# Graph layer: normalised gather, edge sums per node, MLP and residual

A Trainium2 kernel in Tile, and a series of changes to it. Each change is traced through the code, then its result is given.

The kernel normalises node features, sums source features and edge features over each destination node, and passes the sums through a two-layer MLP with a residual. The main loop runs 322 steps, 14 to a block, over 23 blocks of 252 columns. `unpack` and the turns decode packed edge words into `kq` and `kv`, VectorE makes FP8 one-hots from them, `count` multiplies these into per-window counts in `ring`, and `products` multiplies the counts by `h2` in a `pv` PSUM bank for `add_products` to move into `agg`. Edge features in `feat` tiles and the last groups of edges take separate paths, and inputs that break the layout's limits go to a slower path under `tc.If(odd > 0)`. The Python loop fixes the step at which each piece is traced, and slots of small pools pass from tile to tile as their readers finish.

## The inputs

The reference program's inputs, by name, type and shape:

~~~text
x: float32 [6250, 64]
src: int32 [206250]
dst: int32 [206250]
edge_attr_64: float32 [206250, 64]
L0_gnn_W1: float32 [64, 128]
L0_gnn_b1: float32 [128]
L0_gnn_W2: float32 [128, 64]
L0_gnn_b2: float32 [64]
~~~

## The kernel

This version passes the check below. Parts that the changes do not touch are left out, as marked.

~~~python
from contextlib import ExitStack
import concourse.bass as bass
import concourse.tile as tile
from concourse import mybir
from concourse.bass import ds
from concourse.masks import make_identity
from concourse._compat import with_exitstack
F32 = mybir.dt.float32
BF16 = mybir.dt.bfloat16
I32 = mybir.dt.int32
I16 = mybir.dt.int16
U8 = mybir.dt.uint8
F8 = mybir.dt.float8e5
F32R = mybir.dt.float32r
AF = mybir.ActivationFunctionType
OP = mybir.AluOpType
AX = mybir.AxisListType
PSUM = bass.MemoryType.PSUM
P = 128
N = 6250
E = 206250
D = 64
HID = 128
EPS = 1e-5
NP = 126
J = 8
G = -(-E // (P * J))
GN = 256
GB = 2
W = 42
CN = 42
JQ = 4
JP = 3
CT = JQ * JP
CE = CT * P
CQ = JP * P
QS = (0, 9, 20, 24)
WQ = 18
QP = 32
assert WQ <= QP and JQ * QP == 128 and QS[-1] + WQ == CN
WR = 64
WR_BITS = 6
ACOLS = N + W + WR
GP = 18
GA = G - GP
EA = GA * P * J
JL = 4
assert (E - (G - 1) * P * J) <= P * JL and J % JL == 0
HI = 49
LO_BITS = 7
DST_BITS = 13
V = 3
SLOTS = 127
NX = 14
BT = 84
BN = V * BT
NW = 23
SB = 3
ST = 6
STEPS = BT // ST
FRESH = 10
SC = ST * V
TURNS = (2, 8, 12)
TURN = ((0, "k"), (1, "0"), (2, "1"), (2, "v"), (3, "p"))
SPLITS = (7, 8, 9)
CLEARS = (61, 47, 33, 19, 14)
SECOND = (6, 7, 8, 9, 10, 11, 15)
PART = (0, 0, 9, 9, 19, 19, 29, 29, 39, 39, HI)
CHUNKS = ((4, 7), (10, 11), (12, 13))
FIRST_CHUNKS = ((7, 7), (10, 10), (13, 13))
LAST_CHUNKS = ((3, 3), (7, 7), (10, 10))
TAKE = 0
PLACE = 3
GROUPS = (1, 7)
LAST_GROUPS = (1, 5, 9, 12)
LAYERS = {10: 2, 6: 1}
LAST = 0
MORE = V * LAST
assert NW % 2 or not MORE
PAIR = 2 * ST
WPC = 64
TILES = NW * BT + LAST
NWIN = TILES - NX
NS = NWIN * V
IC = -(-NWIN // P)
PC = -(-IC // 2)
FAR = 16383
NC = NS // CN
CV = CN // V
assert NC * CN == NS and BN % CN == 0 and CV * V == CN and NX == CV
RC = P // JQ
NT = -(-NC // RC)
L1 = 256
NR = GN * P * J // L1 // P
Q1 = 64
QA = Q1 + P
assert Q1 % 32 == 0 and Q1 + 96 <= GA < QA
DUMP = N + 2
A8 = 8
WS = 4
WL = 2
WE = 4
MARK = 0x4300
DIGIT_BITS = 0x4200
ONE = 0x3c
TOP = 0x60
HOTS = 2
EB = 36
HT = 18
R = 7 * EB
assert EB % HT == 0 and HT % ST == 0 and 32 * WS == P and 32 * WL >= HI and STEPS % 2 == 0 and FRESH % 2 == 0
HEAD_US = 1.7
STEP_US = 1.04
GATHER_US = 2.0
WORDS_US = 1.7
LAND_US = 4.0
NEED_P = N - 31 * GP - 6
OPENING_US = 8.0
@with_exitstack
def gnn_kernel(ctx: ExitStack, tc: tile.TileContext, x, src_t, dst_t, dst_g, edge, w1, b1, w2, b2, out):
    nc = tc.nc
    start = [b * BN - (NX * V if b > SB else 0) for b in range(NW + 1)] + [NS] * (MORE > 0)
    while start[-1] < N:
        start.append(min(start[-1] + BN, N))
    NB = len(start) - 1
    pairs = [(start[b + 1] - start[b]) // 2 for b in range(NB)]
    assert max(pairs) == NP and 2 * sum(pairs) == N and start[NW] + MORE == NS
    def nodes(b):
        return start[b + 1] - start[b] + (MORE if b == NW - 1 else 0)
    def columns_of_block(b):
        return BN + (MORE if b == NW - 1 else 0)
    def block_of(n):
        b = min(n // STEPS, NW - 1)
        return b, n - b * STEPS
    consts = ctx.enter_context(tc.tile_pool(name="consts", bufs=1))
    dram = ctx.enter_context(tc.tile_pool(name="dram", bufs=1, space=bass.MemoryType.DRAM))
    ps = ctx.enter_context(tc.tile_pool(name="ps", bufs=2, space=PSUM))
    work = ctx.enter_context(tc.tile_pool(name="work", bufs=2))
    small = ctx.enter_context(tc.tile_pool(name="small", bufs=1))
    table = dram.tile([HI * P, D], F32, name="table")
    packed = dram.tile([QA * P * J, 1], I32, name="packed")
    packed_1 = dram.tile([(Q1 + 1) * P * J, 1], I32, name="packed_1")
    agg = consts.tile([P, ACOLS], F32, name="sums")
    h2 = consts.tile([P, HI, 2 * D], F32R, name="h2")
    kq = consts.tile([P, 2, R, 2, 2], BF16, name="kq")
    kv = consts.tile([P, R, 2, 2], BF16, name="kv")
    hotb = consts.tile([P, HOTS, HT, (WS + WL) * A8], I32, name="hotb")
    late = ctx.enter_context(tc.tile_pool(name="late", bufs=1))
    pools = [tc.tile_pool(name=n, bufs=1, reuse_waits="tile") for n in ("lists", "other")]
# ... lines 150 to 152 left out
    firsts_i = small.tile([P, NR], I32, name="firsts_i")
    nc.sync.dma_start(firsts_i.unsqueeze(2), dst_g.rearrange("q h (r k) -> q (h r) k", k=L1)[:, :, 0:1])
    src = pr.tile([P, GA * J], I32, name="src")
    dstn = pr.tile([P, 2, P * J], I32, name="dstn")
# ... lines 157 to 159 left out
    firstp_i = small.tile([1, GP + GA % 2], I32, name="firstp_i")
    nc.scalar.dma_start(firstp_i.rearrange("o (q h k) -> o q h k", h=2, k=1),
                        dst_g[GA // 2:G // 2, :, 0:1].unsqueeze(0))
    xl = consts.tile([P, HI, D], F32, tag="x", name="xl")
    nc.gpsimd.memset(xl[:, HI - 1, :], 0.0)
    thirds = [(0, 16), (16, 32), (32, HI)]
    def load_x(k, queue):
        h0, h1 = thirds[k]
        h1 = min(h1, HI - 1)
        queue.dma_start(xl[:, h0:h1, :], x[h0 * P:h1 * P, :].rearrange("(h l) d -> l h d", l=P))
# ... lines 170 to 172 left out
    zero = small.tile([P, 1], F32, name="zero")
    nc.vector.memset(zero, 0.0)
    starts = small.tile([1, NT * RC], F32, name="starts")
    nc.vector.memset(starts, 0.0)
    ones = consts.tile([P, P], F32, name="ones")
    nc.vector.memset(ones, 1.0)
    onesb = small.tile([P, P], BF16, name="onesb")
    nc.vector.memset(onesb, 1.0)
    minus = small.tile([P, P], BF16, name="minus")
# ... lines 182 to 185 left out
    root = small.tile([P, 1], F32, name="root")
    nc.scalar.activation(root, zero, AF.Sqrt)
    HW = V * P
    iota_hw = small.tile([P, IC + 1], F32, name="iota_hw")
    nc.gpsimd.iota(iota_hw, pattern=[[HW, IC + 1]], base=0, channel_multiplier=0,
                   allow_small_or_imprecise_dtypes=True)
    iota_v = pr.tile([P, P], F32, name="iota_v")
    nc.gpsimd.iota(iota_v, pattern=[[V, P]], base=-HW, channel_multiplier=0,
                   allow_small_or_imprecise_dtypes=True)
    nfirst = small.tile([P, IC], F32, name="nfirst")
    nc.gpsimd.iota(nfirst, pattern=[[HW, IC]], base=0, channel_multiplier=V,
                   allow_small_or_imprecise_dtypes=True)
    shift = consts.tile([P, 2 * P], F32, name="shift")
# ... lines 199 to 201 left out
    iota = consts.tile([P, WR], F32, name="iota")
    nc.gpsimd.iota(iota, pattern=[[1, WR]], base=0, channel_multiplier=0,
                   allow_small_or_imprecise_dtypes=True)
    iota_a = consts.tile([P, A8], BF16, name="iota_a")
    nc.gpsimd.iota(iota_a, pattern=[[4, A8]], base=P, channel_multiplier=0,
                   allow_small_or_imprecise_dtypes=True)
    iota_w = consts.tile([P, WE], BF16, name="iota_w")
    nc.gpsimd.iota(iota_w, pattern=[[1, WE]], base=P, channel_multiplier=0,
                   allow_small_or_imprecise_dtypes=True)
    edge_w = small.tile([P, 4], F32, name="edge_w")
    for k, of in enumerate((1.0 - W, 0.5, WQ - 0.5)):
        nc.gpsimd.memset(edge_w[:, k:k + 1], of)
    needed = small.tile([1, GP], F32, name="needed")
    nc.gpsimd.iota(needed, pattern=[[31, GP]], base=NEED_P, channel_multiplier=0,
                   allow_small_or_imprecise_dtypes=True)
    begins_i = pr.tile([P, NC], I32, name="begins_i")
    nc.gpsimd.iota(begins_i, pattern=[[CV, NC]], base=P, channel_multiplier=-1)
    row_e = small.tile([1, JQ], F32, name="row_e")
    nc.gpsimd.iota(row_e, pattern=[[CQ, JQ]], base=0, channel_multiplier=0, allow_small_or_imprecise_dtypes=True)
    row_n = small.tile([1, RC, JQ], F32, name="row_n")
# ... lines 222 to 224 left out
    iota_q = small.tile([P, CQ], I16, name="iota_q")
    nc.gpsimd.iota(iota_q, pattern=[[CN, CQ]], base=CN - 1, channel_multiplier=0)
    select = consts.tile([P, W], F32, name="select")
# ... lines 228 to 234 left out
    below = small.tile([P, P], BF16, name="below")
    nc.gpsimd.affine_select(below, onesb, pattern=[[1, P]], compare_op=OP.is_gt, fill=0.0,
                            base=0, channel_multiplier=-1)
    srcl = pr.tile([P, 2, P, J], I32, name="srcl")
# ... lines 239 to 243 left out
    inside = small.tile([P, PC + 1], F32, name="inside")
    nc.vector.memset(inside, 0.0)
    bank = ps.tile([P, 512], F32, name="bank", bufs=1)
    nc.vector.memset(bank, 0.0)
    begins = small.tile([P, NC], F32, name="begins")
    nc.vector.tensor_scalar(begins_i, begins_i, P - 1, None, op0=OP.bitwise_and)
    nc.vector.tensor_scalar(begins, begins_i, 0, None, op0=OP.is_equal)
    identb = consts.tile([P, P], BF16, name="identb")
    nc.vector.tensor_copy(identb, ident)
    firsts = small.tile([P, NR], F32, name="firsts")
    nc.vector.tensor_copy(firsts, firsts_i)
    from_hw = pr.tile([P, NR, IC + 1], BF16, name="from_hw")
    nc.vector.tensor_tensor(from_hw, firsts.unsqueeze(2).to_broadcast([P, NR, IC + 1]),
                            iota_hw.unsqueeze(1).to_broadcast([P, NR, IC + 1]), op=OP.is_ge)
    n_hw = small.tile([P, NR], F32, name="n_hw")
    nc.vector.tensor_reduce(n_hw, from_hw, AX.X, OP.add)
    rest = small.tile([P, NR], F32, name="rest")
    nc.vector.scalar_tensor_tensor(rest, n_hw, -float(HW), firsts, op0=OP.mult, op1=OP.add)
    in_hw = pr.tile([P, NR, IC], BF16, name="in_hw")
    nc.vector.tensor_tensor(in_hw, from_hw[:, :, :IC], from_hw[:, :, 1:], op=OP.subtract)
    less = pr.tile([P, NR, P], BF16, tag="less", name="less")
    nc.vector.tensor_tensor(less, rest.unsqueeze(2).to_broadcast([P, NR, P]),
                            iota_v.unsqueeze(1).to_broadcast([P, NR, P]), op=OP.is_lt)
    pf = ps.tile([P, IC], F32, tag="po", name="pf", bufs=1)
# ... lines 268 to 270 left out
    row = small.tile([P, IC], F32, name="row")
    nc.vector.tensor_scalar(row, pf, float(P * NR - 1), 0.0, op0=OP.add, op1=OP.max)
    row_i = small.tile([P, IC], I32, name="row_i")
    nc.vector.tensor_copy(row_i, row)
    middle = small.tile([P, IC], F32, name="middle")
    nc.vector.tensor_scalar(middle, row, float(L1), float(L1 // 2), op0=OP.mult, op1=OP.add)
    nhalf = small.tile([P, IC], F32, name="nhalf")
    nc.vector.tensor_scalar(nhalf, nfirst, -1.0, 0.5, op0=OP.mult, op1=OP.add)
    def gather(rows, source, index, op=OP.bypass):
        nc.gpsimd.indirect_dma_start(out=rows, out_offset=None, in_=source,
                                     in_offset=bass.IndirectOffsetOnAxis(ap=index, axis=0), compute_op=op)
    limit = small.tile([P, IC], F32, name="limit")
    nc.gpsimd.memset(limit[:, :4], float(Q1 * P * J))
    nc.gpsimd.memset(limit[:, 4:], float(EA))
    first = small.tile([P, IC, 2], F32, name="first")
    first_i = small.tile([P, IC], I32, name="first_i")
    rows_of = {}
    def fetch_row(i):
        at = rows_at + i * L1 if i < 11 else squares_at + (i - 11) * L1
        rows_of[i] = agg[:, at:at + L1].bitcast(I32)
        gather(rows_of[i], dst_g.rearrange("q h (r k) -> (q h r) k", k=L1), row_i[:, i:i + 1])
    def seek(i0, n):
        for i in range(i0, i0 + n):
            nc.scalar.activation(agg[:, junk_at:junk_at + L1 // 2].bitcast(BF16), rows_of[i], AF.Sign,
                                 bias=nhalf[:, i:i + 1], accum_out=first[:, i, 1:2])
    def place(i0, n):
        to = first[:, i0:i0 + n, 0]
        nc.vector.scalar_tensor_tensor(to, first[:, i0:i0 + n, 1], -0.5, middle[:, i0:i0 + n],
                                       op0=OP.mult, op1=OP.add)
        nc.vector.tensor_tensor(first_i[:, i0:i0 + n], to, limit[:, i0:i0 + n], op=OP.min)
    rel = consts.tile([P, NT * RC, JQ, JP], BF16, name="rel")
    dst_p = consts.tile([P, GP, J], I32, name="dst_p")
    rel_p = dst_p.bitcast(F32)
    base_i = consts.tile([1, GP], I32, name="base_i")
    row2 = small.tile([P, GP], F32, name="row2")
    starts_i = small.tile([1, NC], I32, name="starts_i")
    cols = small.tile([P, NT + 1], F32, name="cols")
    cols_i = small.tile([P, NT], I32, name="cols_i")
    known = {}
    def chunk_starts(c0, c1, tag="po", bufs=1):
        px = ps.tile([P, GN], F32, tag=tag, name="pstart", bufs=bufs)
# ... lines 312 to 315 left out
        known["s", c0] = px
    def chunk_rows(c0, c1):
        px = known.pop(("s", c0))
        s = starts[:, c0:c1]
        nc.vector.tensor_scalar(s, px[:1, :c1 - c0], float(G * P * J - CE), None, op0=OP.min)
        nc.vector.tensor_copy(starts_i[:, c0:c1], s)
    def chunk_quarters(t0, t1):
        n = (t1 - t0) * RC
        assert n <= JP * RC
        quarters = late.tile([P, JP * RC, JQ], F32, tag="dstq", bufs=2, name="quarters")[0:1, :n]
# ... lines 326 to 328 left out
    def chunk_columns(t0, t1, tag="po", bufs=1):
        px = ps.tile([P, NT + 1], F32, tag=tag, name="pcols", bufs=bufs)
# ... lines 331 to 337 left out
    def chunk_index(t0, t1):
        px = known.pop(("t", t0))
        nc.vector.tensor_copy(cols_i[:, t0:t1], px[:, t0:t1])
        nc.vector.tensor_scalar(cols[:, t0:t1], px[:, t0:t1], -float(CN), float(CN * EA), op0=OP.mult, op1=OP.add)
        if t0 == 0:
            nc.vector.tensor_copy(cols[:, NT:], px[:, NT:])
    pvs = {}
    dsts = {}
    def fetch_dst(t):
        dsts[t] = late.tile([P, CQ], I32, tag="dstq", bufs=2, name="dstq")
        gather(dsts[t], dst_g.rearrange("q h (k o) -> (q h k) o", o=1), cols_i[:, t:t + 1])
    def chunk_nodes(t):
        dst = dsts.pop(t)
        relq = dst.bitcast(F32)
        nc.vector.tensor_scalar(relq, dst, cols[:, NT:], float(CN * RC * t), op0=OP.subtract, op1=OP.subtract)
        nc.vector.scalar_tensor_tensor(relq, iota_q, cols[:, t:t + 1], relq, op0=OP.subtract, op1=OP.max)
        known["n", t] = relq
    def chunk_turn(t):
        relq = known.pop(("n", t)).rearrange("r (p k) -> r k p", k=JP)
        pt = ps.tile([P, JP, P], F32, tag="po", name="pdst", bufs=1)
# ... lines 358 to 371 left out
    def load_chunk(u, k):
# ... lines 373 to 380 left out
        if k < n:
            feats[u][k] = work.tile([P, CT, D], F32, name="feat", bufs=4)
            nc.sync.dma_start(feats[u][k].rearrange("p (q k) d -> p q (k d)", q=JQ),
                              edge[ds(first_edges[u][k], CE), :].rearrange("(q p k) d -> p q (k d)", p=P, k=JP))
    def load(u):
        for k in range(GB):
            load_chunk(u, k)
    hot_of = {}
    by_node = {}
    def chunk_hot(u):
        _, c, n, _ = units[u]
        hot_of[u] = work.tile([P, GB, CT, WQ], F32, tag="hotf", name="hotf")
# ... lines 393 to 406 left out
    def take_sums(b):
        n = sum(units[u][2] for u in of_block[b]) * D
        by_node[b] = spare["by_node"]
        nc.scalar.activation(by_node[b][:, :n], bank[:, :n], AF.Copy)
    def ring_runs(b, a, z):
        if b % 2 == 0:
            return [(a, z, a)]
        own = FRESH * SC
        runs = [(0, own, BN), (own, BN, own), (BN, BN + MORE, own - MORE)]
        return [(max(a, u), min(z, v), c + max(a, u) - u) for u, v, c in runs if max(a, u) < min(z, v)]
    def ring_from(b):
        return min(c for _, _, c in ring_runs(b, 0, columns_of_block(b)))
    def at_columns(b, a, z):
        return [(u, v, c - ring_from(b)) for u, v, c in ring_runs(b, a, z)]
# ... lines 421 to 428 left out
    def tiles_of(g):
        return J if g < G - 1 else JL
    to_add = []
    done_at = [0] * G
    def add_sums():
        for g, pa in to_add:
            done_at[g] = max(made)
            to = agg[:, ds(bases.pop(g), W)]
            nc.vector.tensor_tensor(to, to, pa, op=OP.add)
        to_add.clear()
    hot_g = {}
    def group_hot(g):
        n = tiles_of(g)
        hot_g[g] = spare["hotp"][g % GB]
        nc.vector.tensor_tensor(hot_g[g][:, :n], rel_p[:, g - GA, :n].unsqueeze(2).to_broadcast([P, n, W]),
                                iota[:, :W].unsqueeze(1).to_broadcast([P, n, W]), op=OP.is_equal)
# ... lines 445 to 455 left out
    def read_bases(g, n):
        got = nc.values_load_multi_w_load_instructions(
            base_i[0:1, g - GA:g - GA + n], engines=[mybir.EngineType.DVE], min_val=0, max_val=N - 1,
            skip_runtime_bounds_check_because="clamped to 0 .. N - 1 where base_i is written")[1]
        bases.update({g + i: got[i] for i in range(n)})
# ... lines 461 to 464 left out
    def wide(a, h0, h1):
        return a[:, h0:h1].unsqueeze(2).to_broadcast([P, h1 - h0, D])
    def norm_mean(k):
        h0, h1 = thirds[k]
        nc.vector.tensor_reduce(mean[:, h0:h1], xh[:, h0:h1], AX.X, OP.add)
    def norm_center(k):
        h0, h1 = thirds[k]
        nc.vector.scalar_tensor_tensor(xh[:, h0:h1], wide(mean, h0, h1), -1.0 / D, xh[:, h0:h1], op0=OP.mult, op1=OP.add)
        part = agg[:, squares_at + h0 * D:squares_at + h1 * D].rearrange("p (h d) -> p h d", d=D)
        nc.scalar.activation(part, xh[:, h0:h1], AF.Square)
        squares[k] = part
    def norm_var(k):
        h0, h1 = thirds[k]
        nc.vector.tensor_reduce(var[:, h0:h1], squares.pop(k), AX.X, OP.add)
    def norm_root():
        nc.vector.tensor_scalar(var, var, 1.0 / D, EPS, op0=OP.mult, op1=OP.add)
        nc.scalar.activation(t, var, AF.Sqrt)
# ... lines 482 to 487 left out
    def norm_h(k):
        h0, h1 = thirds[k]
        nc.vector.scalar_tensor_tensor(xh[:, h0:h1], xh[:, h0:h1], 0.0, wide(rs, h0, h1), op0=OP.max, op1=OP.mult)
        nc.sync.dma_start(table.rearrange("(l h) d -> l h d", l=P)[:, h0:h1, :], xh[:, h0:h1])
# ... lines 492 to 499 left out
    def split_lower(k):
        h0, h1 = thirds[k]
        nc.vector.tensor_tensor(h2[:, h0:h1, D:], xh[:, h0:h1], uppers.pop(k), op=OP.subtract)
    def clear(k, n):
        c = start[SB + 1]
        a, z = c + (ACOLS - c) * k // n, c + (ACOLS - c) * (k + 1) // n
        nc.scalar.activation(agg[:, a:z], zero.to_broadcast([P, z - a]), AF.Copy)
# ... lines 507 to 511 left out
    def src_turn(k):
        a, z = parts[k]
        nc.scalar.activation(srcf[:, a * J:z * J], src[:, a * J:z * J], AF.Copy)
        pts[k] = ps.tile([P, J, P], F32, tag="pc", name="psrc")
        for j in range(J):
            nc.tensor.transpose(pts[k][:z - a, j, :], srcf.rearrange("p (g j) -> p g j", j=J)[:, a:z, j], ident)
    def src_copy(k):
        a, z = parts[k]
        nc.scalar.activation(srcl[:z - a, k], pts[k][:z - a].rearrange("q j p -> q p j"), AF.Copy)
    def src_merge(k):
        n = (Q1 + 1, P)[k]
        nc.vector.scalar_tensor_tensor(dstn[:n, k], dstn[:n, k], DST_BITS, srcl[:n, k].rearrange("q p j -> q (p j)"),
                                       op0=OP.logical_shift_left, op1=OP.bitwise_or)
# ... lines 525 to 536 left out
    firstp = small.tile([1, GP], F32, name="firstp")
    nc.vector.tensor_copy(firstp, firstp_i[:, GA % 2:])
    pe = ps.tile([P, GP], F32, tag="po", name="pe", bufs=1)
# ... lines 540 to 551 left out
    w1s = consts.tile([P, HID], F32, name="w1s")
    nc.sync.dma_start(w1s[:D, :], w1)
    nc.sync.dma_start(w1s[D:, :], w1)
    w2s = consts.tile([HID, D], F32, name="w2s")
    nc.sync.dma_start(w2s, w2)
    b1s = consts.tile([HID, 1], F32, name="b1s")
    nc.sync.dma_start(b1s, b1.rearrange("(p o) -> p o", o=1))
    b2s = consts.tile([NP, D], F32, name="b2s")
    nc.sync.dma_start(b2s, b2.partition_broadcast(NP))
    src_p = consts.tile([P, GP * J], I32, name="src_p")
# ... lines 562 to 567 left out
    src_copy(1)
    def table_rows(index, tmp):
        nc.vector.tensor_scalar(tmp, index, LO_BITS, None, op0=OP.logical_shift_right)
        nc.vector.tensor_scalar(index, index, P - 1, None, op0=OP.bitwise_and)
        nc.vector.scalar_tensor_tensor(index, index, float(HI), tmp, op0=OP.mult, op1=OP.add)
    def find_groups():
        nc.vector.tensor_scalar(base_i, row2[0:1, :], 0.0, float(N - 1), op0=OP.max, op1=OP.min)
        nc.vector.tensor_tensor(rel_p, dst_p, row2.unsqueeze(2).to_broadcast([P, GP, J]), op=OP.subtract)
    words_of = {}
    def fetch_words(i0, n, p, index):
        words_of[i0] = late.tile([P, 2, P], I32, name="words", bufs=2)
        for i in range(n):
            gather(words_of[i0][:p, i, :], packed_1[:, :] if i0 < 4 else packed[:, :], index[i])
    def fetch_pair(i0):
        n = min(2, IC - i0)
        fetch_words(i0, n, P, [first_i[:, i:i + 1] for i in range(i0, i0 + n)])
    unpacked = {}
    def unpack(i0, n, p, base, checked):
        words = words_of.pop(i0)[:p, :n]
        code = late.tile([P, 3, 2, 2, P], I16, name="code")
        both = code[:p, 0, :, :n]
        low = words.bitcast(I16).rearrange("p i (s o) -> p i s o", o=2)[..., 0]
        node = late.tile([P, 2, P], I32, name="node")[:p, :n]
        near = late.tile([P, 2, P], I16, name="near")[:p, :n]
        other = late.tile([P, 2, P], I16, name="other")[:p, :n]
        at_k = (i0 + 1) // 2
        def fields():
            nc.vector.tensor_scalar(both[:, 0], low, P - 1, None, op0=OP.bitwise_and)
            nc.vector.tensor_scalar(both[:, 1], low, LO_BITS, (1 << DST_BITS - LO_BITS) - 1,
                                    op0=OP.logical_shift_right, op1=OP.bitwise_and)
            nc.vector.tensor_scalar(node, words, DST_BITS, None, op0=OP.logical_shift_right)
        def offsets():
            for i in range(n):
                nc.vector.tensor_scalar(near[:, i], node[:, i], base[:, i:i + 1], float(V),
                                        op0=OP.subtract, op1=OP.min)
            nc.vector.tensor_scalar(near, near, -1.0, 1.0, op0=OP.max, op1=OP.add)
        def inside_of():
            nc.vector.tensor_scalar(near, near, V, None, op0=OP.bitwise_and)
            nc.vector.tensor_scalar(other[:checked, :, :SLOTS], near[:checked, :, :SLOTS], 0.0, 0.0, op0=OP.is_gt,
                                    op1=OP.add, accum_out=inside[:checked, at_k:at_k + 1])
# ... lines 608 to 618 left out
    def turn_keys(i, p):
        code = unpacked[i]
        pk = ps.tile([P, 512], F32, tag="pv", name="pk").rearrange("s (q i k) -> s q i k", q=2, k=2)
# ... lines 622 to 625 left out
    def turn_values(i, p):
        code = unpacked.pop(i)
        pw = ps.tile([P, 512], F32, tag="po", name="pw", bufs=1)[:, :2 * P].rearrange("s (i k) -> s i k", k=2)
# ... lines 629 to 637 left out
    def key_copies(i, q, cols):
        pk = turned["k", i] if q == 0 else turned.pop(("k", i))
        for a, n, at in in_ring(cols):
            nc.scalar.activation(
                kq[:, q, at:at + n].rearrange("s i k o -> s (i k) o"),
                pk[:, q, a:a + n].rearrange("s i k -> s (i k)").unsqueeze(2).to_broadcast([P, 2 * n, 2]),
                AF.Copy)
    def value_powers(i, cols):
        pw = turned.pop(("v", i))
        for a, n, at in in_ring(cols):
            nc.scalar.activation(
                kv[:, at:at + n].rearrange("s i k o -> s (i k) o"),
                pw[:, a:a + n].rearrange("s i k -> s (i k)").unsqueeze(2).to_broadcast([P, 2 * n, 2]),
                AF.Copy)
# ... lines 652 to 657 left out
    def unpack_pair(i0):
        n = min(2, IC - i0)
        return unpack(i0, n, P, nfirst[:, i0:i0 + n], min(P, NWIN - i0 * P) if n == 1 else P)
    SX = (SB + 1) * BT - NX
    def columns(i):
        a, z = i * P, min(i * P + P, NWIN)
        mid = min(max(SX, a), z)
        return [(u - a, v - a, u + o) for u, v, o in ((a, mid, 0), (mid, z, NX)) if u < v]
    second_n = consts.tile([1, NX], I32, name="second_n")
    second_b = small.tile([NX, 1], F32, name="second_b")
    flags = {}
    def second_ends():
        ends = small.tile([P, IC + 1], F32, name="ends")
        nc.vector.memset(ends[:, IC:], float(EA))
        nc.vector.tensor_scalar(ends[:, :IC], first[:, :, 0], float(EA), None, op0=OP.min)
        pn = ps.tile([P, IC], F32, tag="po", name="pnext", bufs=1)
# ... lines 674 to 676 left out
    def second_flags():
        ends, pn = flags["ends"], flags.pop("next")
        flag = small.tile([P, IC], BF16, name="flag")
        nc.vector.scalar_tensor_tensor(flag, pn, -float(SLOTS), ends[:, :IC], op0=OP.add, op1=OP.is_gt)
        flags["flag"] = flag
    def second_ranks():
        flag = flags["flag"]
        prk = ps.tile([P, IC], F32, tag="po", name="prk", bufs=1)
# ... lines 685 to 689 left out
    def second_picks():
        flag, ends, prk = flags["flag"], flags["ends"], flags.pop("rank")
        fl = small.tile([P, 4, IC], F32, name="fl")
# ... lines 693 to 698 left out
        pick = late.tile([P, IC, NX], F32, tag="part", name="pick")
# ... lines 700 to 702 left out
    def second_words():
        pick, of, one = flags["pick"], flags["of"], flags["one"]
        pxn = ps.tile([P, 2 + NX], F32, tag="po", name="pxn", bufs=1)
# ... lines 706 to 711 left out
    def second_found():
        px, pn = flags.pop("found")
        second_i = small.tile([NX, 1], I32, name="second_i")
# ... lines 715 to 718 left out
    def second_fetch():
        queue.insert(0, (WORDS_US / 2, lambda: fetch_words(2 * PC, 1, NX, [flags.pop("i")[:, :]])))
    RP = 4
    bad = small.tile([P, 2 + 2 * RP], F32, name="bad")
    sums_of = small.tile([P, 3], F32, name="sums_of")
    found = small.tile([1, 5], F32, name="found")
    def outside(k):
        over = ps.tile([P, 512], F32, tag="po", name="over", bufs=1)[:, :GP * J]
        nc.scalar.activation(over, rel_p.rearrange("p g j -> p (g j)"), AF.Relu, scale=1.0 if k else -1.0,
                             bias=edge_w[:, 0:1] if k else 0.0, accum_out=bad[:, k:k + 1])
    def inside_rel(n):
        part, k = divmod(n, 2)
        m = NC * CT // RP
        a = rel[:, :NC].rearrange("p c q k -> p (c q k)")[:, part * m:(part + 1) * m]
        over = ps.tile([P, 512], F32, tag="po", name="over", bufs=1)[:, :m]
        nc.scalar.activation(over, a, AF.Sign, scale=-1.0 if k else 1.0, bias=edge_w[:, 1 + k:2 + k],
                             accum_out=bad[:, 2 + n:3 + n])
    def limits():
# ... lines 737 to 741 left out
        pb = ps.tile([P, 3], F32, tag="po", name="pb", bufs=1)
        nc.tensor.matmul(pb, ones, sums_of, start=True, stop=True)
        known["b"] = pb
    odd_i = small.tile([1, 1], I32, name="odd_i")
    def limits_found():
        pb = known.pop("b")
        nc.vector.tensor_scalar(found[:, 0:1], pb[:1, 0:1], 0.0, None, op0=OP.is_gt)
        nc.vector.tensor_scalar(found[:, 1:2], pb[:1, 1:2], float(EA), None, op0=OP.not_equal)
        nc.vector.tensor_scalar(found[:, 2:3], pb[:1, 2:3], 2.0 * EA, None, op0=OP.not_equal)
        nc.vector.tensor_reduce(found[:, 4:5], found[:, :4], AX.X, OP.add)
        nc.vector.tensor_copy(odd_i, found[:, 4:5])
    made = [0, 0]
    NSTEP = -(-TILES // ST)
    codes = {}
    hots = {}
    AHEAD = 2
    def encode(k):
        c, n = k * EB % R, min(EB, TILES - k * EB)
        at = work.tile([P, EB, 2, A8], BF16, name="at", bufs=1)
        of = work.tile([P, EB, 2, WE], BF16, name="of", bufs=1)
        for to, iota_k, m, key in ((at, iota_a, A8, kq[:, 0]), (of, iota_w, WE, kq[:, 1])):
            nc.vector.tensor_tensor(
                to[:, :n].rearrange("s i k (m o) -> s (i k) m o", o=2),
                iota_k.rearrange("s (m o) -> s m o", o=2).unsqueeze(1).to_broadcast([P, 2 * n, m // 2, 2]),
                key[:, c:c + n].rearrange("s i k o -> s (i k) o").unsqueeze(2).to_broadcast([P, 2 * n, m // 2, 2]),
                op=OP.is_equal)
        pairs_of = of[:, :n].rearrange("s i k (m o) -> s (i k) m o", o=2)
        nc.vector.tensor_tensor(pairs_of, pairs_of, kv[:, c:c + n].rearrange("s i k o -> s (i k) o").unsqueeze(2)
                                .to_broadcast([P, 2 * n, WE // 2, 2]), op=OP.mult)
        codes[k] = at, of
    def rows_of_tiles(j):
        if j * HT >= TILES:
            return
        at, of = codes[j * HT // EB]
        o, n = j * HT % EB, min(HT, TILES - j * HT)
        hot = hotb[:, j % HOTS]
        for k, c, m in ((0, 0, WS), (1, WS * A8, WL)):
            nc.vector.tensor_tensor(
                hot[:SLOTS, :n, c:c + m * A8].rearrange("s i (w a) -> s i w a", a=A8),
                at[:SLOTS, o:o + n, k].unsqueeze(2).to_broadcast([SLOTS, n, m, A8]),
                of[:SLOTS, o:o + n, k, :m].unsqueeze(3).to_broadcast([SLOTS, n, m, A8]), op=OP.mult)
        hots[j] = hot.bitcast(F8)
    def count(n):
        t0 = (n - 1) * ST
        pc = ps.tile([P, 1024], F32, tag="pc", name="pc")
        for j in range(PAIR):
            hot = hots[(t0 + j) // HT][:, (t0 + j) % HT]
            nc.tensor.matmul(pc[:, j * WPC:j * WPC + HI], hot[:, :P], hot[:, P:P + HI], start=True, stop=True)
        b, s = block_of(n - 1)
        (_, _, c), = ring_runs(b, s * SC, s * SC + PAIR * V)
        nc.scalar.activation(ring[:, :, c:c + PAIR * V].rearrange("p h (m k) -> p h m k", k=V),
                             pc[:, :PAIR * WPC].bitcast(U8).rearrange("p (m h k) -> p h m k", h=WPC, k=4)[:, :HI, :, :V],
                             AF.Copy)
    def products(b, a, z):
        if a == 0:
            pvs[b] = ps.tile([P, 512], F32, tag="pv", name="pv")[:, :columns_of_block(b)]
        c = ring_from(b)
        for h in range(a, z):
            nc.tensor.matmul(pvs[b], h2[:, h, :], ring[:, h, c:c + columns_of_block(b)], start=(h == 0), stop=(h == HI - 1))
    after = consts.tile([P, HI * D], F32, tag="x", name="after")
    XB = 4
    spare = {}
    at = [0]
    def cut(n):
        at[0] += n
        assert at[0] <= HI * D
        return after[:, at[0] - n:at[0]]
    kept = [(b, min(b + XB, NW), b // XB % 2) for b in range(0, NW, XB)] + [(NW, NB, 2)]
    xs = [cut(n * 2 * D)[:NP].rearrange("p (b k d) -> p b k d", b=n, k=2) for n in (XB, XB, NB - NW)]
    xs_of = {b: xs[slot][:, b - b0] for b0, b1, slot in kept for b in range(b0, b1)}
    hids = [cut(BN)]
    spare["sum_p"] = cut(GB * W).rearrange("p (b w) -> p b w", b=GB)
    spare["by_node"] = cut(columns_of_block(NW - 1) // CN * D)
    tail = cut(NX * V)
    hids.append(spare["by_node"][:, :BN])
# ... lines 817 to 819 left out
    SECONDS = [(SB + 1) * STEPS + FRESH + 1 + 4 * k for k in range(-(-NX // 2))]
    def add_products(b):
        pv = pvs.pop(b)
        n = nodes(b)
        for a, z, c in at_columns(b, 0, n):
            to = agg[:, start[b] + a:start[b] + z]
            if b <= SB:
                nc.vector.tensor_copy(to, pv[:, c:c + z - a])
            else:
                nc.vector.tensor_tensor(to, to, pv[:, c:c + z - a], op=OP.add)
        if b == SB:
            for a, z, c in at_columns(b, n, n + NX * V):
                nc.vector.tensor_copy(tail[:, a - n:z - n], pv[:, c:c + z - a])
    def add_seconds(k):
        n = min(2, NX - k)
        node = nc.values_load_multi_w_load_instructions(
            second_n[0:1, k:k + n], engines=[mybir.EngineType.DVE], min_val=0, max_val=DUMP,
            skip_runtime_bounds_check_because="sums of a node's number and 0, at most DUMP by a min")[1]
        for j in range(n):
            to = agg[:, ds(node[j], V)]
            nc.vector.tensor_tensor(to, to, tail[:, (k + j) * V:(k + j + 1) * V], op=OP.add)
    def residual(g):
        b0, b1, slot = kept[g]
        assert all(b in stored for k in range(g) if kept[k][2] == slot for b in range(*kept[k][:2]))
        b = b0
        while b < b1:
            z = b + 1
            while z < b1 and pairs[z] == pairs[b]:
                z += 1
            to = xs[slot][:, b - b0:z - b0]
            if pairs[b] < NP:
                nc.vector.memset(to[pairs[b] // 64 * 64:], 0.0)
            nc.sync.dma_start(to[:pairs[b]], x[start[b]:start[z], :].rearrange("(b p k) d -> p b k d", p=pairs[b], k=2))
            b = z
    def add_b2(g):
        b0, b1, slot = kept[g]
        n = 2 * (b1 - b0)
        biased.update(range(b0, b1))
        to = xs[slot][:, :b1 - b0].rearrange("p b k d -> p (b k) d")
        nc.vector.tensor_tensor(to, to, b2s.unsqueeze(1).to_broadcast([NP, n, D]), op=OP.add)
    outs = {}
    stored = set()
    biased = set()
    def mlp_hidden(b, k=0):
        n = start[b + 1] - start[b]
        made[b >= NW] = start[b + 1]
        ph = ps.tile([P, BN], F32, tag="pc" if k else "po", name="ph", bufs=2 if k else 1)
        nc.tensor.matmul(ph[:, :n], w1s, agg[:, start[b]:start[b + 1]], start=True, stop=True)
        outs[b] = hids[k]
        nc.scalar.activation(outs[b][:, :n], ph[:, :n], AF.Relu, bias=b1s)
    def mlp_product(b, k=0):
        hid = outs[b]
        po = ps.tile([P, 2, D], F32, tag="pc" if k else "po", name="po", bufs=2 if k else 1)
# ... lines 873 to 875 left out
    def mlp_add(b):
        assert b in biased
        y = xs_of[b][:pairs[b]]
        nc.vector.tensor_tensor(y, outs.pop(b)[:pairs[b]], y, op=OP.add)
    def mlp_store(b):
        stored.add(b)
        nc.sync.dma_start(out[start[b]:start[b + 1], :].rearrange("(p k) d -> p k d", k=2), xs_of[b][:pairs[b]])
    parts_of = {}
    def load_h(g):
        parts_of[g] = work.tile([P, J, D], F32, name="pfeat", bufs=4)
# ... lines 886 to 900 left out
    def pool_until(us):
        while queue and pool[0] <= us:
            cost, f = queue.pop(0)
            pool[0] += cost
            f()
    def features_h(g):
        read_bases(g, 1)
        sum_group(g, parts_of.pop(g))
        if g + 4 < G:
            fetch_h(g + 4)
# ... lines 911 to 925 left out
    nc.sync.dma_start(everything[:Q1], dstn[:Q1, 0])
    chunk_starts(0, 2 * RC, "pc", 2)
    src_hi = late.tile([P, GP * J], I32, tag="part", name="src_hi")
    table_rows(src_p, src_hi)
    norm_h(1)
    chunk_rows(0, 2 * RC)
    chunk_quarters(0, 2)
    chunk_columns(0, 2, "pc", 2)
    norm_h(2)
    pools[0].__exit__(None, None, None)
    ring = ctx.enter_context(pools[1]).tile([P, HI, (STEPS + FRESH) * SC], F32R, name="ring")
    chunk_index(0, 2)
# ... lines 938 to 946 left out
    before = {
# ... lines 948 to 956 left out
        100: [lambda: outside(0), lambda: outside(1)],
        (NW - 1) * STEPS + 8: [limits],
        (NW - 1) * STEPS + 9: [limits_found],
    }
    for k, n in enumerate(CLEARS):
        before.setdefault(n, []).append(lambda k=k: clear(k, len(CLEARS)))
    for n in range(2 * RP):
        before.setdefault(106 + 14 * n, []).append(lambda n=n: inside_rel(n))
# ... lines 965 to 967 left out
    for n, f in zip(SECOND, (second_ends, second_flags, second_ranks, second_picks, second_words, second_found, second_fetch)):
        before.setdefault(n, []).append(f)
    def deadline(c):
        return c // EB * EB // ST - EB // ST + AHEAD - 1
    turns = {}
    tops = {}
    def encoded(n):
        return ((n - AHEAD) * ST // EB + 2) * EB
    def unpack_later(n, f):
        fs = []
        before.setdefault(n, []).append(lambda: fs.extend(f()))
        for k in range(4):
            before.setdefault(n + k, []).append(lambda k=k: fs[k]())
    def turn_later(n, i, p, cols):
        for k, f in TURN:
            (turns if f in "kv" else tops).setdefault(n + k, []).append(
                {"k": lambda: turn_keys(i, p), "v": lambda: turn_values(i, p), "0": lambda: key_copies(i, 0, cols),
                 "1": lambda: key_copies(i, 1, cols), "p": lambda: value_powers(i, cols)}[f])
    for i in range(1, IC):
        c0, c1 = columns(i)[0][2], columns(i)[-1][2] + columns(i)[-1][1] - columns(i)[-1][0]
        n = min((n for n in range(deadline(c0) + 1 - TURN[-1][0]) if n % STEPS in TURNS and c1 - R <= encoded(n)),
                key=lambda n: (TURNS.index(n % STEPS), -n))
        if i > 1 and i % 2 == 0:
            before.setdefault(max(n - 20, 3), []).append(lambda i=i: i > 2 and queue.insert(
                0, (WORDS_US * 2, lambda: fetch_pair(i))))
            unpack_later(n - 4, lambda i=i: unpack_pair(i))
        assert n <= (NW - 1) * STEPS + 7
        turn_later(n, i, P, columns(i))
    n = 23
    assert n + TURN[-1][0] <= deadline(SX)
    unpack_later(n - 4, lambda: unpack(2 * PC, 1, NX, second_b, NX))
    turn_later(n, 2 * PC, NX, [(0, NX, SX)])
    for t in range(1, NT):
        n = 78 + 14 * t
        before.setdefault(n, []).append(lambda t=t: t > 1 and queue.insert(0, (GATHER_US, lambda: fetch_dst(t))))
        n = 33 if t == 1 else 87 + 14 * t
        before.setdefault(n, []).append(lambda t=t: chunk_nodes(t))
        before.setdefault(n + 2 + (t > 1), []).append(lambda t=t: chunk_turn(t))
    def clock(n):
        return n * HEAD_US if n < STEPS else STEPS * HEAD_US + (n - STEPS) * STEP_US
    for g in range(len(kept)):
        n = 40 + 4 * g if g < 2 else 94 if kept[g][2] == 2 else XB * g * STEPS + 10
        before.setdefault(n, []).append(lambda g=g: residual(g))
        before.setdefault(min(n + 12, NSTEP - 1), []).append(lambda g=g: add_b2(g))
    ready = []
    queued = set()
    later = {}
    def at_step(step, f, *a):
        later.setdefault(step, []).append(lambda: f(*a))
    def mlp(m, n, late):
        for k, f in zip((0, late, late + 1, late + 2), (mlp_hidden, mlp_product, mlp_add, mlp_store)):
            at_step(n + k, f, m)
    for b in range(NW):
        n = b * STEPS
        for u, at_c in zip(of_block[b], FIRST_CHUNKS if b == 0 else CHUNKS if b < NW - 1 else LAST_CHUNKS):
            at_step(n + at_c[0] - 2, chunk_hot, u)
            for c in range(units[u][2]):
                at_step(n + at_c[c], chunk_sum, u, c)
        if b < NW - 1:
            at_step(n + STEPS + TAKE, take_sums, b)
            for u in of_block[b]:
                at_step(n + STEPS + PLACE, chunk_place, u)
    h_next = GA
    def add_later(n):
        upto = h_next
        def f():
            add_sums()
            for m in range(NW + 1, NB):
                if (start[m + 1] + 30) * (E / N) <= upto * P * J and m not in queued:
                    queued.add(m)
                    ready.append(m)
        at_step(n, f)
    assert len(PART) == FRESH + 1
    for n in range(NSTEP):
        b, s = block_of(n)
        for f in tops.get(n, []) + before.get(n, []):
            f()
        if n % 2:
            count(n)
        if n % (HT // ST) == 0:
            rows_of_tiles(n // (HT // ST) + 1)
        if n % (EB // ST) == AHEAD and n // (EB // ST) * EB + EB < TILES:
            encode(n // (EB // ST) + 1)
        if b and 1 <= s < FRESH:
            products(b - 1, PART[s], PART[s + 1])
        if b and s == FRESH:
            add_products(b - 1)
            if b - 1 > SB:
                ready.append(b - 1)
        if n in SECONDS:
            k = SECONDS.index(n)
            add_seconds(2 * k)
            if 2 * k + 2 >= NX:
                ready[:0] = range(SB + 1)
        if s in LAYERS and ready:
            mlp(ready.pop(0), n, LAYERS[s])
        for f in later.pop(n, []) + turns.pop(n, []):
            f()
        if n >= 3:
            if s in (GROUPS if b < NW - 1 else LAST_GROUPS) and h_next < G and fetched.get(h_next, 1e9) + LAND_US <= clock(n + 2):
                group_hot(h_next)
                at_step(n + 2, features_h, h_next)
# ... lines 1070 to 1073 left out
            pool_until(clock(n) + LAND_US)
    pool_until(2 * NSTEP * STEP_US)
    for n in sorted(later):
        for f in later[n]:
            f()
    add_sums()
    b = NW - 1
    take_sums(b)
    ends = [m for m in range(NW + 1, NB) if m not in queued and
            (start[m + 1] + 30) * (E / N) <= h_next * P * J] + ready
    queued.update(ends)
    pieces = [lambda: [chunk_place(u) for u in of_block[b]]]
    for m in ends:
        pieces += [lambda f=f, m=m: f(m) for f in (mlp_hidden, mlp_product)]
        pieces.append(lambda m=m: [mlp_add(m), mlp_store(m)])
    rest = range(h_next, G)
    for g in rest[:GB]:
        group_hot(g)
    def last_group(g):
        add_sums()
        if g >= h_next + GB:
            group_hot(g)
        features_h(g)
    pieces += [lambda g=g: last_group(g) for g in rest]
    for k, f in enumerate(pieces):
        products(b, HI * k // (len(pieces) + 1), HI * (k + 1) // (len(pieces) + 1))
        f()
    products(b, HI * len(pieces) // (len(pieces) + 1), HI)
    add_sums()
    h_next = G
    add_products(b)
    last = [b] + [m for m in range(NW, NB) if m not in queued]
    assert len(last) <= 3
    for k, m in enumerate(last):
        mlp_hidden(m, k)
    for k, m in enumerate(last):
        mlp_product(m, k)
# ... lines 1111 to 1113 left out
    for g in range(GA, G):
        assert done_at[g] <= 31 * (g - GA) + NEED_P, (g, done_at[g], 31 * (g - GA) + NEED_P)
    order.__exit__(None, None, None)
    odd = nc.values_load(odd_i, min_val=0, max_val=4)
    with tc.If(odd > 0):
# ... lines 1119 to 1121 left out
        top = small.tile([P, 2, 2], F32, name="top")
        dst4 = [work.tile([P, P * J // 2], I32, tag="feat", bufs=4, name="dst4") for _ in range(4)]
        for k in range(4):
            nc.sync.dma_start(dst4[k], dst_g[:, k // 2, k % 2 * (P * J // 2):(k % 2 + 1) * (P * J // 2)])
        wides = [work.tile([1, G], dt, tag="hotf", name="wides") for dt in (F32, I32)]
        for which in (OP.min, OP.max):
# ... lines 1128 to 1130 left out
            diag2 = work.tile([P, P, 2], F32, tag="pfeat", bufs=4, name="diag2")
            nc.vector.tensor_tensor(diag2, ident.unsqueeze(2).to_broadcast([P, P, 2]),
                                    top[:, :, 0].unsqueeze(1).to_broadcast([P, P, 2]), op=OP.mult)
            pe2 = ps.tile([P, GN], F32, tag="po", name="pe2", bufs=1)
            nc.tensor.matmul(pe2, ones, diag2.rearrange("p q h -> p (q h)"), start=True, stop=True)
            if which == OP.min:
                nc.vector.tensor_copy(firsts_of, pe2[:, :G])
                nc.vector.tensor_scalar(bases_of, firsts_of[0:1, :], 0.0, float(N - 1), op0=OP.max, op1=OP.min)
        nc.vector.tensor_tensor(wides[0], pe2[0:1, :G], firsts_of[0:1, :], op=OP.subtract)
        nc.vector.tensor_scalar(wides[1], wides[0], float(WR), None, op0=OP.add)
        nc.vector.tensor_scalar(wides[1], wides[1], WR_BITS, None, op0=OP.arith_shift_right)
        with tc.For_i(0, G, 1) as g:
            feat = work.tile([P, J, D], F32, tag="pfeat", bufs=4, name="feat2")
            hsrc = work.tile([P, J, D], F32, tag="pfeat", bufs=4, name="hsrc")
# ... lines 1145 to 1147 left out
            index = work.tile([P, J], I32, name="index", bufs=1)
            nc.sync.dma_start(index, src_t[:, ds(g * J, J)])
            index_hi = work.tile([P, J], I32, name="index_hi", bufs=1)
            table_rows(index, index_hi)
            dst_1 = work.tile([P, J], I32, name="dst_1", bufs=1)
            nc.sync.dma_start(dst_1, dst_t[:, ds(g * J, J)])
            left = work.tile([P, J], F32, name="left", bufs=1)
            nc.vector.tensor_tensor(left, dst_1, firsts_of[:, ds(g, 1)].to_broadcast([P, J]), op=OP.subtract)
            for j in range(J):
                gather(hsrc[:, j, :], table[:, :], index[:, j:j + 1])
            first_n = nc.values_load(bases_of[0:1, ds(g, 1)], engines=[mybir.EngineType.DVE],
                                     min_val=0, max_val=N - 1)
            more = nc.values_load(wides[1][0:1, ds(g, 1)], min_val=0, max_val=N // WR + 1)
            with tc.For_i(0, more, 1) as w:
                hot = work.tile([P, J, WR], F32, tag="pfeat", bufs=4, name="hotr")
                nc.vector.tensor_tensor(hot, left.unsqueeze(2).to_broadcast([P, J, WR]),
                                        iota.unsqueeze(1).to_broadcast([P, J, WR]), op=OP.is_equal)
                nc.vector.tensor_scalar(left, left, float(WR), None, op0=OP.subtract)
                pr2 = ps.tile([D, WR], F32, tag="po", name="pr2", bufs=1)
                for j in range(J):
# ... lines 1168 to 1178 left out
def kernel(x, src, dst, edge_attr_64, L0_gnn_W1, L0_gnn_b1, L0_gnn_W2, L0_gnn_b2):
# ... lines 1180 to 1189 left out
    def by_tiles(a):
        return np.ascontiguousarray(a[:G * P * J].reshape(G, P, J).transpose(1, 0, 2).reshape(P, G * J))
# ... lines 1192 to 1203 left out
    args = [nc.dram_tensor(f"in_{k}", a.shape, mybir.dt.from_np(a.dtype), kind="ExternalInput").ap()
            for k, a in arrays.items()]
    args.append(nc.dram_tensor("out_y", (N, D), F32, kind="ExternalOutput").ap())
# ... lines 1207 to 1211 left out
~~~

## The check

Each version is built for the chip and then run in the instruction-level simulator with its race detector on. The run must end, and the outputs must be finite and agree with the reference within bounds. A version can fail by a data race (a PSUM bank conflict among them), a semaphore race, a deadlock, NaN or inf, wrong values, a read of memory that it has not written, or a refusal by the build. The simulator fills memory that was never written with NaN and refuses most reads of bytes that still belong to an earlier tile. Tile gives a tile its slot at its first write; tiles of one tag take their slots in the order in which the code first writes them, while other ready work may be reordered; a deadlock over slots is found when the kernel is built.

## Change 1, to the kernel above

~~~diff
--- before.py
+++ after.py
@@ -60,20 +60,23 @@
 STEPS = BT // ST
 FRESH = 10
 SC = ST * V
-TURNS = (2, 8, 12)
+TURNS = (13, 8, 3)
 TURN = ((0, "k"), (1, "0"), (2, "1"), (2, "v"), (3, "p"))
 SPLITS = (7, 8, 9)
 CLEARS = (61, 47, 33, 19, 14)
 SECOND = (6, 7, 8, 9, 10, 11, 15)
-PART = (0, 0, 9, 9, 19, 19, 29, 29, 39, 39, HI)
-CHUNKS = ((4, 7), (10, 11), (12, 13))
+PART = (0, 0, 10, 10, 20, 20, 30, 30, 40, 40, HI)
+CHUNKS = ((7, 7), (11, 11), (13, 13))
 FIRST_CHUNKS = ((7, 7), (10, 10), (13, 13))
 LAST_CHUNKS = ((3, 3), (7, 7), (10, 10))
 TAKE = 0
 PLACE = 3
-GROUPS = (1, 7)
+GROUPS = (1, 3)
 LAST_GROUPS = (1, 5, 9, 12)
-LAYERS = {10: 2, 6: 1}
+LAYERS = {11: 2, 5: 1}
+EARLY = 7
+EARLY_PARTS = {9: (0, 8), 10: (8, 20), 11: (20, 28), 12: (28, 41), 13: (41, HI)}
+BY_VECTOR = 24
 LAST = 0
 MORE = V * LAST
 assert NW % 2 or not MORE
@@ -789,15 +792,22 @@
             nc.tensor.matmul(pc[:, j * WPC:j * WPC + HI], hot[:, :P], hot[:, P:P + HI], start=True, stop=True)
         b, s = block_of(n - 1)
         (_, _, c), = ring_runs(b, s * SC, s * SC + PAIR * V)
-        nc.scalar.activation(ring[:, :, c:c + PAIR * V].rearrange("p h (m k) -> p h m k", k=V),
-                             pc[:, :PAIR * WPC].bitcast(U8).rearrange("p (m h k) -> p h m k", h=WPC, k=4)[:, :HI, :, :V],
-                             AF.Copy)
-    def products(b, a, z):
-        if a == 0:
+        to = ring[:, :, c:c + PAIR * V].rearrange("p h (m k) -> p h m k", k=V)
+        of = pc[:, :PAIR * WPC].bitcast(U8).rearrange("p (m h k) -> p h m k", h=WPC, k=4)[:, :HI, :, :V]
+        own = HI - (BY_VECTOR if n == NSTEP - 1 else 0)
+        nc.scalar.activation(to[:, :own], of[:, :own], AF.Copy)
+        if own < HI:
+            nc.vector.tensor_copy(to[:, own:], of[:, own:])
+    def products(b, a, z, part=None):
+        if b not in pvs:
             pvs[b] = ps.tile([P, 512], F32, tag="pv", name="pv")[:, :columns_of_block(b)]
-        c = ring_from(b)
+        c0 = ring_from(b)
+        runs = [(c0, columns_of_block(b))] if part is None else [(c, v - u) for u, v, c in ring_runs(b, *part)]
         for h in range(a, z):
-            nc.tensor.matmul(pvs[b], h2[:, h, :], ring[:, h, c:c + columns_of_block(b)], start=(h == 0), stop=(h == HI - 1))
+            for c, n in runs:
+                nc.tensor.matmul(pvs[b][:, c - c0:c - c0 + n], h2[:, h, :], ring[:, h, c:c + n],
+                                 start=(h == 0 and c == runs[0][0] and not (part and part[0])),
+                                 stop=(h == HI - 1 and not (part and part[1] < columns_of_block(b))))
     after = consts.tile([P, HI * D], F32, tag="x", name="after")
     XB = 4
     spare = {}
@@ -985,8 +995,8 @@
                  "1": lambda: key_copies(i, 1, cols), "p": lambda: value_powers(i, cols)}[f])
     for i in range(1, IC):
         c0, c1 = columns(i)[0][2], columns(i)[-1][2] + columns(i)[-1][1] - columns(i)[-1][0]
-        n = min((n for n in range(deadline(c0) + 1 - TURN[-1][0]) if n % STEPS in TURNS and c1 - R <= encoded(n)),
-                key=lambda n: (TURNS.index(n % STEPS), -n))
+        n = min((n for n in range(deadline(c0) + 1 - TURN[-1][0]) if n % STEPS in (TURNS if i > 1 else (2,)) and c1 - R <= encoded(n)),
+                key=lambda n: (i > 1 and TURNS.index(n % STEPS), -n))
         if i > 1 and i % 2 == 0:
             before.setdefault(max(n - 20, 3), []).append(lambda i=i: i > 2 and queue.insert(
                 0, (WORDS_US * 2, lambda: fetch_pair(i))))
@@ -1050,6 +1060,8 @@
             encode(n // (EB // ST) + 1)
         if b and 1 <= s < FRESH:
             products(b - 1, PART[s], PART[s + 1])
+        if b == NW - 1 and s in EARLY_PARTS:
+            products(b, *EARLY_PARTS[s], part=(0, EARLY * SC))
         if b and s == FRESH:
             add_products(b - 1)
             if b - 1 > SB:
@@ -1096,9 +1108,9 @@
         features_h(g)
     pieces += [lambda g=g: last_group(g) for g in rest]
     for k, f in enumerate(pieces):
-        products(b, HI * k // (len(pieces) + 1), HI * (k + 1) // (len(pieces) + 1))
+        products(b, HI * k // (len(pieces) + 1), HI * (k + 1) // (len(pieces) + 1), (EARLY * SC, columns_of_block(b)))
         f()
-    products(b, HI * len(pieces) // (len(pieces) + 1), HI)
+    products(b, HI * len(pieces) // (len(pieces) + 1), HI, (EARLY * SC, columns_of_block(b)))
     add_sums()
     h_next = G
     add_products(b)
~~~

The change retimes turns, chunks, groups and layers, pins the `i == 1` turn to residue 2, multiplies the last block in two column parts, and splits the final `count` copy between two engines. Two things are to be checked: whether the single `code` slot can pass from the second-tile `unpack` to the pair at `i == 2`, and whether the later part of `pvs[NW - 1]` overwrites before accumulating without `start`.

For `i == 2` the turn step `n` lies between 20 and 34. Residue 13 is preferred and gives 27, so `unpack_later(n - 4, ...)` puts `fields()`, the first write of the pair's `code`, at step 23. The second-tile `code` is unpacked from step 19, read by `turn_keys` at the end of 23 and by `turn_values` at the end of 25. `code` has one slot, so the VectorE write at 23 waits for `turn_values`. Behind it in VectorE's written order, which `tc.manual_schedule()` keeps, stands `chunk_hot` of block 1's second unit, at 14 + 11 - 2 = 23. `chunk_sum` at 25 needs that `hotf`, and `later.pop(n, []) + turns.pop(n, [])` traces its matmuls before `turn_values`; `tc.manual_schedule()` keeps TensorE's matmuls in that order. The circle is write, `chunk_hot`, `chunk_sum`, `turn_values`, write. The unread `feat` tiles keep their slots too.

The early matmul at `h == 0` has `start`, which clears the bits of the whole 2 KiB bank, so columns 126 to 251 overwrite first and then add. That place holds; the `code` slot stops the build.

Verdict: it deadlocks.

Result: the version deadlocked.

~~~text
DeadlockException: Deadlock detected!
Tile code_1014 (needed by I-1018, InstTensorScalarPtr from kernel.py::598) is waiting for a slot of tag 'code' (without tag= or offset=, a tile's tag is its name) of pool 'late' (bufs=1); all of that tag's slots are held by code_902.
Tile feat_1095 (needed by I-1096, InstDMACopy from kernel.py::386) is waiting for a slot of tag 'feat' (without tag= or offset=, a tile's tag is its name) of pool 'work' (bufs=4); all of that tag's slots are held by feat_1004, feat_806, feat_820, feat_990.
If the tiles on a line above must be live at the same time, raise bufs= for their tag or give some of them another tag.
  line 1219, in kernel: with tile.TileContext(nc) as tc:
~~~

## Change 2, to the kernel above

~~~diff
--- before.py
+++ after.py
@@ -60,20 +60,23 @@
 STEPS = BT // ST
 FRESH = 10
 SC = ST * V
-TURNS = (2, 8, 12)
+TURNS = (13, 8, 3)
 TURN = ((0, "k"), (1, "0"), (2, "1"), (2, "v"), (3, "p"))
 SPLITS = (7, 8, 9)
 CLEARS = (61, 47, 33, 19, 14)
 SECOND = (6, 7, 8, 9, 10, 11, 15)
-PART = (0, 0, 9, 9, 19, 19, 29, 29, 39, 39, HI)
-CHUNKS = ((4, 7), (10, 11), (12, 13))
+PART = (0, 0, 10, 10, 20, 20, 30, 30, 40, 40, HI)
+CHUNKS = ((7, 7), (11, 11), (13, 13))
 FIRST_CHUNKS = ((7, 7), (10, 10), (13, 13))
 LAST_CHUNKS = ((3, 3), (7, 7), (10, 10))
 TAKE = 0
 PLACE = 3
-GROUPS = (1, 7)
+GROUPS = (1, 3)
 LAST_GROUPS = (1, 5, 9, 12)
-LAYERS = {10: 2, 6: 1}
+LAYERS = {11: 2, 5: 1}
+EARLY = 7
+EARLY_PARTS = {9: (0, 8), 10: (8, 20), 11: (20, 28), 12: (28, 41), 13: (41, HI)}
+BY_VECTOR = 24
 LAST = 0
 MORE = V * LAST
 assert NW % 2 or not MORE
@@ -789,15 +792,22 @@
             nc.tensor.matmul(pc[:, j * WPC:j * WPC + HI], hot[:, :P], hot[:, P:P + HI], start=True, stop=True)
         b, s = block_of(n - 1)
         (_, _, c), = ring_runs(b, s * SC, s * SC + PAIR * V)
-        nc.scalar.activation(ring[:, :, c:c + PAIR * V].rearrange("p h (m k) -> p h m k", k=V),
-                             pc[:, :PAIR * WPC].bitcast(U8).rearrange("p (m h k) -> p h m k", h=WPC, k=4)[:, :HI, :, :V],
-                             AF.Copy)
-    def products(b, a, z):
-        if a == 0:
+        to = ring[:, :, c:c + PAIR * V].rearrange("p h (m k) -> p h m k", k=V)
+        of = pc[:, :PAIR * WPC].bitcast(U8).rearrange("p (m h k) -> p h m k", h=WPC, k=4)[:, :HI, :, :V]
+        own = HI - (BY_VECTOR if n == NSTEP - 1 else 0)
+        nc.scalar.activation(to[:, :own], of[:, :own], AF.Copy)
+        if own < HI:
+            nc.vector.tensor_copy(to[:, own:], of[:, own:])
+    def products(b, a, z, part=None):
+        if b not in pvs:
             pvs[b] = ps.tile([P, 512], F32, tag="pv", name="pv")[:, :columns_of_block(b)]
-        c = ring_from(b)
+        c0 = ring_from(b)
+        runs = [(c0, columns_of_block(b))] if part is None else [(c, v - u) for u, v, c in ring_runs(b, *part)]
         for h in range(a, z):
-            nc.tensor.matmul(pvs[b], h2[:, h, :], ring[:, h, c:c + columns_of_block(b)], start=(h == 0), stop=(h == HI - 1))
+            for c, n in runs:
+                nc.tensor.matmul(pvs[b][:, c - c0:c - c0 + n], h2[:, h, :], ring[:, h, c:c + n],
+                                 start=(h == 0 and c == runs[0][0] and not (part and part[0])),
+                                 stop=(h == HI - 1 and not (part and part[1] < columns_of_block(b))))
     after = consts.tile([P, HI * D], F32, tag="x", name="after")
     XB = 4
     spare = {}
@@ -985,8 +995,8 @@
                  "1": lambda: key_copies(i, 1, cols), "p": lambda: value_powers(i, cols)}[f])
     for i in range(1, IC):
         c0, c1 = columns(i)[0][2], columns(i)[-1][2] + columns(i)[-1][1] - columns(i)[-1][0]
-        n = min((n for n in range(deadline(c0) + 1 - TURN[-1][0]) if n % STEPS in TURNS and c1 - R <= encoded(n)),
-                key=lambda n: (TURNS.index(n % STEPS), -n))
+        n = min((n for n in range(deadline(c0) + 1 - TURN[-1][0]) if n % STEPS in (TURNS if i > 2 else (2,)) and c1 - R <= encoded(n)),
+                key=lambda n: (i > 2 and TURNS.index(n % STEPS), -n))
         if i > 1 and i % 2 == 0:
             before.setdefault(max(n - 20, 3), []).append(lambda i=i: i > 2 and queue.insert(
                 0, (WORDS_US * 2, lambda: fetch_pair(i))))
@@ -1096,9 +1106,9 @@
         features_h(g)
     pieces += [lambda g=g: last_group(g) for g in rest]
     for k, f in enumerate(pieces):
-        products(b, HI * k // (len(pieces) + 1), HI * (k + 1) // (len(pieces) + 1))
+        products(b, HI * k // (len(pieces) + 1), HI * (k + 1) // (len(pieces) + 1), (EARLY * SC, columns_of_block(b)))
         f()
-    products(b, HI * len(pieces) // (len(pieces) + 1), HI)
+    products(b, HI * len(pieces) // (len(pieces) + 1), HI, (EARLY * SC, columns_of_block(b)))
     add_sums()
     h_next = G
     add_products(b)
~~~

The change retimes turns and layers, pins turns `i == 1` and `i == 2` to residue 2, splits the final `count` copy, and gives `products` a column range used in the closing loop. Two things are to be checked: whether the second-tile turn has finished reading `code` when the pair at `i == 2` needs its slot, and whether matmuls write every column of `pvs[NW - 1]` that `add_products` reads.

The second-tile turn has `n = 23`: its `code` is unpacked over steps 19 to 22, read by `turn_keys` at the end of 23, and by `turn_values`, which pops `unpacked`, at the end of 25. For `i == 2` the step lies between 20 and 34 and residue 2 gives 30, so `unpack_later(n - 4, ...)` first writes the pair's `code` at 26. Both reads are traced before that write, and the slot passes on.

The closing calls hand `products` the part `(EARLY * SC, columns_of_block(b))`, which is (126, 252) for block 22. That block is even, so `runs` is `[(126, 126)]`, and all 49 values of `h` write only columns 126 to 251. The diff defines `EARLY_PARTS` but adds no call with it. `add_products(22)` adds all 252 columns of `pv` into `agg`; columns 0 to 125 still belong, but for what `chunk_place` writes, to an earlier `pv` tile, and such a read is refused. `not (part and part[0])` also leaves the group without `start`, on whatever written-bits the bank holds; where they are set, its first matmul adds onto bytes of the earlier tile.

Verdict: it reads memory that it has not written, or goes out of bounds.

Result: the version read memory that it had not written, or went out of bounds.

~~~text
RuntimeError: Attempt to read data for psum tensor pv_8380 (id: 288) accessed memory that's potentially conflicting with
  - pv_7797 (line 803, id: 268)
~~~

## Change 3, to the kernel above

~~~diff
--- before.py
+++ after.py
@@ -60,20 +60,23 @@
 STEPS = BT // ST
 FRESH = 10
 SC = ST * V
-TURNS = (2, 8, 12)
+TURNS = (1, 8, 12)
 TURN = ((0, "k"), (1, "0"), (2, "1"), (2, "v"), (3, "p"))
 SPLITS = (7, 8, 9)
 CLEARS = (61, 47, 33, 19, 14)
 SECOND = (6, 7, 8, 9, 10, 11, 15)
-PART = (0, 0, 9, 9, 19, 19, 29, 29, 39, 39, HI)
-CHUNKS = ((4, 7), (10, 11), (12, 13))
+PART = (0, 0, 10, 10, 20, 20, 30, 30, 40, 40, HI)
+CHUNKS = ((7, 7), (11, 11), (13, 13))
 FIRST_CHUNKS = ((7, 7), (10, 10), (13, 13))
 LAST_CHUNKS = ((3, 3), (7, 7), (10, 10))
 TAKE = 0
 PLACE = 3
-GROUPS = (1, 7)
+GROUPS = (1, 3)
 LAST_GROUPS = (1, 5, 9, 12)
-LAYERS = {10: 2, 6: 1}
+LAYERS = {11: 2, 5: 1}
+EARLY = 7
+EARLY_PARTS = {9: (0, 8), 10: (8, 20), 11: (20, 28), 12: (28, 41), 13: (41, HI)}
+BY_VECTOR = 24
 LAST = 0
 MORE = V * LAST
 assert NW % 2 or not MORE
@@ -789,15 +792,22 @@
             nc.tensor.matmul(pc[:, j * WPC:j * WPC + HI], hot[:, :P], hot[:, P:P + HI], start=True, stop=True)
         b, s = block_of(n - 1)
         (_, _, c), = ring_runs(b, s * SC, s * SC + PAIR * V)
-        nc.scalar.activation(ring[:, :, c:c + PAIR * V].rearrange("p h (m k) -> p h m k", k=V),
-                             pc[:, :PAIR * WPC].bitcast(U8).rearrange("p (m h k) -> p h m k", h=WPC, k=4)[:, :HI, :, :V],
-                             AF.Copy)
-    def products(b, a, z):
-        if a == 0:
+        to = ring[:, :, c:c + PAIR * V].rearrange("p h (m k) -> p h m k", k=V)
+        of = pc[:, :PAIR * WPC].bitcast(U8).rearrange("p (m h k) -> p h m k", h=WPC, k=4)[:, :HI, :, :V]
+        own = HI - (BY_VECTOR if n == NSTEP - 1 else 0)
+        nc.scalar.activation(to[:, :own], of[:, :own], AF.Copy)
+        if own < HI:
+            nc.vector.tensor_copy(to[:, own:], of[:, own:])
+    def products(b, a, z, part=None):
+        if b not in pvs:
             pvs[b] = ps.tile([P, 512], F32, tag="pv", name="pv")[:, :columns_of_block(b)]
-        c = ring_from(b)
+        c0 = ring_from(b)
+        runs = [(c0, columns_of_block(b))] if part is None else [(c, v - u) for u, v, c in ring_runs(b, *part)]
         for h in range(a, z):
-            nc.tensor.matmul(pvs[b], h2[:, h, :], ring[:, h, c:c + columns_of_block(b)], start=(h == 0), stop=(h == HI - 1))
+            for c, n in runs:
+                nc.tensor.matmul(pvs[b][:, c - c0:c - c0 + n], h2[:, h, :], ring[:, h, c:c + n],
+                                 start=(h == 0 and c == runs[0][0] and not (part and part[0])),
+                                 stop=(h == HI - 1 and not (part and part[1] < columns_of_block(b))))
     after = consts.tile([P, HI * D], F32, tag="x", name="after")
     XB = 4
     spare = {}
@@ -1050,6 +1060,8 @@
             encode(n // (EB // ST) + 1)
         if b and 1 <= s < FRESH:
             products(b - 1, PART[s], PART[s + 1])
+        if b == NW - 1 and s in EARLY_PARTS:
+            products(b, *EARLY_PARTS[s], part=(0, EARLY * SC))
         if b and s == FRESH:
             add_products(b - 1)
             if b - 1 > SB:
@@ -1096,9 +1108,9 @@
         features_h(g)
     pieces += [lambda g=g: last_group(g) for g in rest]
     for k, f in enumerate(pieces):
-        products(b, HI * k // (len(pieces) + 1), HI * (k + 1) // (len(pieces) + 1))
+        products(b, HI * k // (len(pieces) + 1), HI * (k + 1) // (len(pieces) + 1), (EARLY * SC, columns_of_block(b)))
         f()
-    products(b, HI * len(pieces) // (len(pieces) + 1), HI)
+    products(b, HI * len(pieces) // (len(pieces) + 1), HI, (EARLY * SC, columns_of_block(b)))
     add_sums()
     h_next = G
     add_products(b)
~~~

The change moves turns, chunks, groups and layers to other steps, starts the last block's first `EARLY * SC` columns inside the main loop, and splits the final `count` copy between two engines. Two things are to be checked: whether the later columns of `pvs[NW - 1]`, opened without `start`, overwrite before accumulating, and whether the two `pv` slots suffice for `pk`, `pvs[NW - 2]` and `pvs[NW - 1]`.

Block 22 is even, so its two parts are columns 0 to 125 and 126 to 251 of one [P, 512] F32 tile, a single 2 KiB bank. The early call at step 317 has `h == 0` and `part[0]` of 0, so it carries `start` and writes all 128 partitions. The Trainium skill's PSUM page says that such a matmul clears the written-bits of the whole bank over the quadrants it writes. The early matmuls then set bits only in their own columns and reach `h` = 48 at step 321. In the closing calls the later columns therefore meet clear bits at `h == 0` and overwrite; the 48 matmuls after it add. No other `start` falls in this tile.

The last turn, `i == 14`, has its step between 272 and 292, and residue 1 gives 281; `key_copies` read its `pk` at 282 and 283. `pvs[21]` opens at 309, `pvs[22]` at 317, and `add_products(21)` reads the former at 318. In block 22 two `pv` tiles share two slots, with no `pk` among them.

The pair at `i == 2` gets step 29, so its `code` is first written at 25 and waits for the second tile's `turn_values` at the end of 25. The `chunk_sum` matmuls traced before that take their `hotf` from `chunk_hot` at 14 + 11 - 2 = 23, ahead of the waiting write, so the single `code` slot passes on as well.

Verdict: it passes the check.

Result: the version passed the check.
